# A change to a kernel

A Trainium2 kernel in raw Bass. Each change is traced through the code before it is run; then its result is given, and at the end why.

## The inputs

From the reference program:

~~~python
kernel_name = 'mk_gnn_ffn_d4_gnn_r32_7aec33'
~~~

The reference program's inputs, by name, type and shape:

~~~text
x: float32 [3125, 256]
src: int32 [53125]
dst: int32 [53125]
edge_attr_3: float32 [53125, 3]
edge_weight: float32 [53125]
L0_gnn_W_neigh: float32 [256, 256]
L0_gnn_W_self: float32 [256, 256]
L0_gnn_b_self: float32 [256]
L0_ffn_attention_mask: float32 [8, 1, 1, 128]
L0_ffn_wr: float32 [256, 1]
L0_ffn_br: float32 [1]
L0_ffn_w1: float32 [256, 1024]
L0_ffn_b1: float32 [1024]
L0_ffn_w2: float32 [1024, 256]
L0_ffn_b2: float32 [256]
L1_gnn_W: float32 [256, 256]
L1_gnn_a_src: float32 [8, 32]
L1_gnn_a_dst: float32 [8, 32]
L1_gnn_edge_W: float32 [256, 3]
L1_gnn_edge_b: float32 [256]
L1_gnn_bias: float32 [256]
L1_ffn_gate_w: float32 [256, 8]
L1_ffn_gate_b: float32 [8]
L1_ffn_w1: float32 [8, 256, 1024]
L1_ffn_b1: float32 [8, 1024]
L1_ffn_w2: float32 [8, 1024, 256]
L1_ffn_b2: float32 [8, 256]
L2_gnn_weight_l: float32 [256, 256]
L2_gnn_bias_l: float32 [256]
L2_gnn_weight_r: float32 [256, 256]
L2_gnn_bias_r: float32 [256]
L2_ffn_gamma: float32 [256]
L2_ffn_beta: float32 [256]
L2_ffn_Wr: float32 [256, 8]
L2_ffn_br: float32 [8]
L2_ffn_W1: float32 [8, 256, 512]
L2_ffn_b1: float32 [8, 512]
L2_ffn_W2: float32 [8, 512, 256]
L2_ffn_b2: float32 [8, 256]
L3_gnn_W1: float32 [256, 128]
L3_gnn_b1: float32 [128]
L3_gnn_W2: float32 [128, 256]
L3_gnn_b2: float32 [256]
L3_ffn_W1: float32 [256, 1024]
L3_ffn_b1: float32 [1024]
L3_ffn_Wg: float32 [1024, 8]
L3_ffn_bg: float32 [8]
L3_ffn_Wd: float32 [8, 1024, 256]
L3_ffn_bd: float32 [8, 256]
~~~

## The kernel

This version passes the check below. Parts that the changes do not touch are left out, as marked.

~~~python
import concourse.bass as bass
from concourse import mybir
from concourse.bass import ds
from contextlib import ExitStack
F32, I32, U32 = mybir.dt.float32, mybir.dt.int32, mybir.dt.uint32
ALU, ACT, AX = mybir.AluOpType, mybir.ActivationFunctionType, mybir.AxisListType
P = 128
NODES, D = 3125, 256
EDGES = 53125
NT = 26
ROWS = NT * P
FULL = NODES // P
REST = NODES - FULL * P
ET = 416
U = 16
H = U // 2
Q = 4
PARTS = U // Q
EPS = 1e-5
LN_FIRST = 12
BF16 = mybir.dt.bfloat16
ST = 25
SRC = ST * P
BANKS = 7
REGS = 32
CELLS = BANKS * 512
TC = ET // 4
# ... lines 28 to 30 left out
def tensors(nc, g, stack):
    def sb(name, shape, dt=F32):
        return stack.enter_context(nc.sbuf_tensor(g.tag + name, shape, dt))
    g.x = sb("x_nodes", [P, NT, D])
    g.xn = sb("xn_nodes", [P, NT, D])
    g.acc = sb("edge_sums", [P, NT, D])
# ... lines 37 to 41 left out
    g.window = sb("dst_window", [1, ET], I32)
    g.ident = sb("identity", [P, P])
    g.iota = sb("iota_row", [P, 2 * P])
    g.ones = sb("ones", [P, P])
    g.node_id = sb("node_id", [P, NT])
    g.eps = sb("eps", [P, 1])
    g.stats = sb("ln_stats", [P, NT, 6])
    g.mv = sb("ln_mean_var", [P, NT, 2])
    g.rstd = sb("ln_rstd", [P, NT])
# ... lines 51 to 55 left out
    g.weights = nc.dram_tensor("edge_weights", (CELLS * SRC, 1), F32).ap()
    g.weights_in = [nc.alloc_semaphore(f"weights_in{k}") for k in range(2)]
    g.ps = [stack.enter_context(nc.psum_tensor(f"bank{b}", [P, 512], F32)) for b in range(8)]
def load_graph(nc, g, a):
    with ExitStack() as stack:
        sem = lambda n: nc.alloc_semaphore(g.tag + n)
        x_cleared, x_loaded, idx_loaded = sem("x_cleared"), sem("x_loaded"), sem("idx_loaded")
        consts, ident0, win = sem("consts"), sem("ident_cleared"), sem("win_ready")
        win_sum, step = sem("win_sum"), sem("window_step")
        wi = stack.enter_context(nc.sbuf_tensor(g.tag + "window_tile", [1, ET], I32))
        df = stack.enter_context(nc.sbuf_tensor(g.tag + "dst_f", [P, ET], F32))
        block = stack.enter_context(nc.Block(g.tag + "load_graph"))
# ... lines 68 to 101 left out
        def _(pe):
            pe.wait_ge(win, 1)
            pe.wait_ge(consts, 7)
            nc.tensor.matmul(g.ps[0][:, 0:ET], g.ones[0:1, :], df[0:1, :], start=True, stop=True).then_inc(win_sum, 1)
# ... lines 106 to 119 left out
def layer_norm(nc, g, table, meanwhile=None):
    with ExitStack() as stack:
        sem = lambda n: nc.alloc_semaphore(g.tag + n)
        stat, aggr, root, inv, shifted, normed, scaled, stored = (sem("ln_" + n) for n in ("stat", "aggr", "root", "inv", "shifted", "normed", "scaled", "stored"))
        shift = stack.enter_context(nc.sbuf_tensor(g.tag + "ln_shift", [P, NT], F32))
        block = stack.enter_context(nc.Block(g.tag + "layer_norm"))
        halves, BY_ACT = ((0, LN_FIRST), (LN_FIRST, NT)), LN_FIRST + 4
        @block.vector
        def _(dve):
            def statistics(lo, hi):
                for t in range(lo, hi):
                    nc.vector.bn_stats(g.stats[:, t, :], g.x[:, t, :]).then_inc(stat, 1)
                dve.wait_ge(stat, hi)
                for t in range(lo, hi):
                    nc.vector.bn_aggr(g.mv[:, t, :], g.stats[:, t, :]).then_inc(aggr, 1)
# ... lines 135 to 150 left out
            def rooted(h):
                lo, hi = halves[h]
                act.wait_ge(aggr, hi)
                nc.scalar.activation(g.rstd[:, lo:hi], g.mv[:, lo:hi, 1], ACT.Sqrt, bias=g.eps[:, 0:1]).then_inc(root, 1)
            def normalize(lo, hi):
                for t in range(lo, hi):
                    nc.scalar.activation(g.xn[:, t, :], g.x[:, t, :], ACT.Identity, bias=shift[:, t:t + 1], scale=g.rstd[:, t:t + 1]).then_inc(scaled, 1)
# ... lines 158 to 189 left out
def turn_sums(nc, g, name, chunks, den_t=None, den=None):
    with ExitStack() as stack:
        turned, back = nc.alloc_semaphore(g.tag + name + "_turned"), [nc.alloc_semaphore(g.tag + name + f"_back{k}") for k in range(2)]
        block = stack.enter_context(nc.Block(g.tag + name + "_turn_sums"))
        W, acc = chunks * P, g.acc[:, :, :].rearrange("p t d -> p (t d)")
# ... lines 195 to 222 left out
def project(nc, g, name, weights, bias, width, stage, finish, chunks=2, meanwhile=None):
    K = len(weights)
    with ExitStack() as stack:
        sem = lambda n: nc.alloc_semaphore(g.tag + name + n)
        staged = [sem(f"_staged{k}") for k in range(K)]
        turned, lhs_ready, product, used = sem("_turned"), sem("_lhs_ready"), sem("_product"), sem("_used")
        rows = stack.enter_context(nc.sbuf_tensor(g.tag + name + "_rows", [P, 2, K, chunks * P], F32))
        lhs = stack.enter_context(nc.sbuf_tensor(g.tag + name + "_lhs", [P, 2, K * chunks * P], F32))
        block = stack.enter_context(nc.Block(g.tag + name))
# ... lines 232 to 237 left out
        def _(sp):
            if meanwhile is not None:
                meanwhile(sp)
        @block.gpsimd
        def _(pool):
            if any(who == "pool" for who, f in stage):
                with nc.gpsimd.Fori(0, NT // 2) as i:
                    for s in range(2):
                        staging(pool, "pool", 2 * i + s, s)
        @block.tensor
        def _(pe):
            pe.sem_inc(turned, 2)
            pe.sem_inc(product, 2)
            def turn(i):
# ... lines 252 to 260 left out
            def multiply(i):
# ... lines 262 to 304 left out
def load_weights(nc, g, name, pairs):
    with ExitStack() as stack:
        loaded = nc.alloc_semaphore(g.tag + name + "_loaded")
        block = stack.enter_context(nc.Block(g.tag + name + "_load"))
        @block.sync
        def _(sp):
            for dst, src in pairs:
                sp.dma_start(dst, src).then_inc(loaded, 16)
            sp.wait_ge(loaded, 16 * len(pairs))
def loads(nc, g, name, pairs):
    loaded = nc.alloc_semaphore(g.tag + name + "_loaded")
# ... lines 316 to 320 left out
def rows_in(w, c=P):
    return w.rearrange("(c p) n -> p c n", p=c)
def across(v):
    return v.rearrange("(o n) -> o n", o=1).to_broadcast([P, v.shape[0]])
def layer0_gnn(nc, g, a, table):
    with ExitStack() as stack:
        sb = lambda n, s: stack.enter_context(nc.sbuf_tensor(g.tag + n, s, F32))
        w_self, w_neigh, b_self, inv = sb("w_self", [P, 2, D]), sb("w_neigh", [P, 2, D]), sb("b_self", [1, D]), sb("inv_deg", [P, NT])
# ... lines 329 to 334 left out
def layer0_sums(nc, g, a, table, w_self, b_self, inv):
    key_rows = nc.dram_tensor("key_rows", (ET * P,), F32).ap()
    with ExitStack() as stack:
        sem = lambda n: nc.alloc_semaphore(g.tag + "sum_" + n)
        sb = lambda n, s, d=F32: stack.enter_context(nc.sbuf_tensor(g.tag + "sum_" + n, s, d))
        gathered = [sem(f"gathered{u}") for u in range(U)]
        spread = [sem(f"spread{k}") for k in range(2)]
        zeroed, weights_in, shared = sem("weights_zeroed"), sem("weights_in"), sem("shared")
        cleared, negated, far, hot, summed, added, rows_in_, row_key, stored, step, numbered, last_seen = (sem(n) for n in (
            "cleared", "negated", "far", "hot", "tile_summed", "tile_added", "rows_in", "row_key", "stored", "step", "numbered", "last_seen"))
        matched, counted, turned, lifted, product, used, done = (sem(n) for n in (
            "matched", "counted", "turned", "lifted", "product", "used", "done"))
        zeros = sb("zeros", [P, SRC // 2])
        edge_w, left, addends = sb("edge_w", [P, ET]), sb("edge_w_left", [P, ET]), sb("addends", [P, ET, 4], BF16)
# ... lines 349 to 357 left out
        block = stack.enter_context(nc.Block(g.tag + "sum_edges"))
# ... lines 359 to 389 left out
        def _(pe):
            def count(c):
# ... lines 392 to 400 left out
            def turn(n):
                if n >= 1:
                    pe.wait_ge(lifted, n)
                for c in range(2):
                    last = nc.tensor.transpose(g.ps[5][:, c * P:(c + 1) * P], g.xn[:, n, c * P:(c + 1) * P], g.ident[:, :])
                last.then_inc(turned, 1)
# ... lines 407 to 540 left out
def layer0_neighbours(nc, g, w_neigh, inv):
    with ExitStack() as stack:
        product, added = nc.alloc_semaphore(g.tag + "nb_product"), nc.alloc_semaphore(g.tag + "nb_added")
        block = stack.enter_context(nc.Block(g.tag + "neighbours"))
# ... lines 545 to 553 left out
        def _(dve):
            for t in range(NT):
                dve.wait_ge(product, t + 1)
                nc.vector.scalar_tensor_tensor(out=g.x[:, t, :], in0=g.ps[t % 8][:, 0:D], scalar=inv[:, t:t + 1], in1=g.x[:, t, :],
                                               op0=ALU.mult, op1=ALU.add).then_inc(added, 1)
            dve.wait_ge(added, NT)
def turn_nodes(nc, g, xnt):
    with ExitStack() as stack:
        turned, placed = nc.alloc_semaphore(g.tag + "turn_turned"), [nc.alloc_semaphore(g.tag + f"turn_placed{k}") for k in range(2)]
        block = stack.enter_context(nc.Block(g.tag + "turn_nodes"))
        placing = lambda t: (xnt[:, :, t * P:(t + 1) * P], g.ps[t % 4][:, 0:D].rearrange("p (c n) -> p c n", c=2))
        @block.tensor
        def _(pe):
            for t in range(NT):
                if t >= 4:
                    pe.wait_ge(placed[t % 2], (t - 4) // 2 + 1)
                nc.tensor.transpose(g.ps[t % 4][:, 0:P], g.xn[:, t, 0:P], g.ident[:, :])
                nc.tensor.transpose(g.ps[t % 4][:, P:D], g.xn[:, t, P:D], g.ident[:, :]).then_inc(turned, 1)
        @block.vector
        def _(dve):
            for t in range(0, NT, 2):
                dve.wait_ge(turned, t + 1)
                nc.vector.tensor_copy(*placing(t)).then_inc(placed[0], 1)
        @block.scalar
        def _(act):
            for t in range(1, NT, 2):
                act.wait_ge(turned, t + 1)
                nc.scalar.activation(*placing(t), ACT.Copy).then_inc(placed[1], 1)
# ... lines 582 to 586 left out
def layer0_ffn(nc, g, a, table):
    scratch = nc.dram_tensor("score_scratch", (ROWS,), F32).ap()
    with ExitStack() as stack:
        sb = lambda n, s: stack.enter_context(nc.sbuf_tensor(g.tag + n, s, F32))
# ... lines 591 to 598 left out
        with ExitStack() as s2:
            sem = lambda n: nc.alloc_semaphore(g.tag + "mod_" + n)
# ... lines 601 to 604 left out
            before = s2.enter_context(nc.sbuf_tensor(g.tag + "before", [P, P], F32))
            dot, scored, turned_scores, copied, stored, across_in = (sem(n) for n in ("dot", "scored", "turned_scores", "scores_copied", "scores_stored", "scores_across"))
# ... lines 607 to 610 left out
            def _(pool):
                nc.gpsimd.affine_select(out=before[:, :], in_=g.ones[:, :], compare_op=ALU.is_gt, fill=0.0, base=0,
                                        pattern=[[-1, P]], channel_multiplier=1).then_inc(passed, 1)
                for t in range(0, NT):
                    nc.gpsimd.tensor_tensor(g.x[:, ds(t, 1), :], g.x[:, ds(t, 1), :], g.xn[:, ds(t, 1), :], ALU.add).then_inc(passed, 1)
                place_weights(nc, g, pool, 0, PLACED[0])
            @block.sync
            def _(sp):
                sp.wait_ge(copied, 1)
                sp.dma_start(scratch.rearrange("(t p) -> t p", p=P), score_rows[:, :]).then_inc(stored, 16)
                sp.wait_ge(stored, 16)
                sp.dma_start(srow[:, :], across(scratch)).then_inc(across_in, 16)
            @block.tensor
            def _(pe):
                pe.wait_ge(scored, 1)
                nc.tensor.transpose(g.ps[6][0:NT, 0:P], scores[:, 0:NT], g.ident[:, :]).then_inc(turned_scores, 1)
# ... lines 627 to 644 left out
            def _(act):
# ... lines 646 to 648 left out
                for i in range(0, ROWS // G):
                    for f in range(NF):
# ... lines 651 to 653 left out
                        nc.scalar.activation(ht[:, f, :], g.ps[f % 4][:, 0:G], ACT.Gelu_apprx_tanh,
                                             bias=b1[:, f:f + 1]).then_inc(active, 1)
                    for s in range(2):
                        act.wait_ge(summed, 2 * i + s + 3)
                        nc.scalar.activation(g.acc[:, ds(2 * i + s, 1), :], g.ps[4 + s][:, 0:D], ACT.Copy).then_inc(used, 1)
            @block.vector
            def _(dve):
# ... lines 661 to 672 left out
                for t in range(FULL + 1):
                    for k, (lo, hi, op, to) in enumerate(((0, t * P, ALU.is_ge, ahead), (t * P, NODES, ALU.is_gt, above))):
                        if n >= 3:
                            dve.wait_ge(ranked, n - 2)
                        if hi > lo:
                            nc.vector.tensor_scalar(junk[:, k, lo:hi], srow[:, lo:hi], scores[:, t:t + 1], 0.0, op, ALU.add,
# ... lines 679 to 693 left out
                nc.vector.tensor_tensor(above[:, :], above[:, :], ahead[:, :], ALU.add).then_inc(selected, 1)
                dve.wait_ge(selected, 1)
                nc.vector.tensor_tensor(above[:, :], above[:, :], same[:, :], ALU.add).then_inc(selected, 1)
                dve.wait_ge(selected, 2)
                nc.vector.scalar_tensor_tensor(out=gate[:, :], in0=above[:, :], scalar=float(KEEP), in1=scores[:, :],
                                               op0=ALU.is_lt, op1=ALU.mult).then_inc(selected, 1)
                dve.wait_ge(selected, 3)
                dve.wait_ge(passed, NT + 1)
                dve.wait_ge(used, NT + 2)
                for t in range(0, NT):
                    nc.vector.scalar_tensor_tensor(out=g.x[:, ds(t, 1), :], in0=g.acc[:, ds(t, 1), :], scalar=gate[:, ds(t, 1)],
                                                   in1=g.x[:, ds(t, 1), :], op0=ALU.mult, op1=ALU.add)
HEADS, HD = 8, 32
ENC = 3 * 3 * 3 + 3
SLOPE = 0.2
CH = 16
CT = ET // CH
CE = CT * P
AW = HEADS + D + HEADS
def layer1_gnn(nc, g, a, table):
    htable = nc.dram_tensor("gat_rows", (ROWS, HEADS + D), F32).ap()
    kept = nc.dram_tensor("kept_rows", (ET // Q, P, Q, D), F32).ap()
    with ExitStack() as stack:
        sb = lambda n, s, d=F32: stack.enter_context(nc.sbuf_tensor(g.tag + n, s, d))
        alpha, bias = sb("alpha", [P, ET, HEADS]), sb("bias", [P, D])
        dst = g.acc[:, :, :].rearrange("p t d -> p (t d)")[:, 0:CE + 2].bitcast(I32)
        gat_features(nc, g, a, htable, kept, alpha, dst, bias)
# ... lines 721 to 749 stand in the diff
                for c in range(2):
                    v = blockd[:, c, :].rearrange("p (k h) -> p k h", k=2)
                    nc.gpsimd.affine_select(out=v, in_=v, compare_op=ALU.is_ge, fill=0.0, base=c * P,
                                            pattern=[[0, 2], [-HD, HEADS]], channel_multiplier=1).then_inc(masked, 1)
                pool.wait_ge(masked, 2)
                for c in range(2):
                    v = blockd[:, c, :].rearrange("p (k h) -> p k h", k=2)
                    nc.gpsimd.affine_select(out=v, in_=v, compare_op=ALU.is_ge, fill=0.0, base=HD - 1 - c * P,
# ... lines 758 to 832 stand in the diff
        gathered = [sem(f"gathered{u}") for u in range(U)]
        attrs = [sem(f"attrs{q}") for q in range(PARTS)]
        dst_loaded, put = sem("dst_chunks"), [sem(f"rows_put{q}") for q in range(PARTS)]
        hot, looked, encoded, relued, based, mixed, reduced = (sem(n) for n in (
            "hot", "looked_up", "encoded", "relued", "based", "mixed", "reduced"))
        sb = lambda n, s, d=F32: stack.enter_context(nc.sbuf_tensor(g.tag + "s_" + n, s, d))
        rows = sb("rows", [P, U, HEADS + D])
        dst, onehot_t = sb("dst_across", [P, PARTS, Q * P], I32), sb("onehot_t", [P, 4, 2, P])
        enc, mix, edge_attr = sb("enc", [P, 4, D]), sb("mix", [P, 4, D]), sb("edge_attr", [ENC, PARTS, Q * P], BF16)
        ones_set = sem("ones_set")
        base_score = g.acct[:, :, :].rearrange("p c n -> p (c n)")[:, 0:ET * HEADS].rearrange("p (t h) -> p t h", h=HEADS)
        block = stack.enter_context(nc.Block(g.tag + "edge_scores"))
        hflat = hs[:, :, :].rearrange("p t d -> p (t d)")
        @block.gpsimd
        def _(pool):
            for t in range(ET):
                if t >= U and t % Q == 0:
                    pool.wait_ge(put[t // Q % PARTS], 16 * (t // U))
                nc.gpsimd.indirect_dma_start(rows[:, t % U, :], None, htable,
                                             bass.IndirectOffsetOnAxis(ap=g.srcc[:, t:t + 1].bitcast(U32), axis=0)).then_inc(gathered[t % U], 16)
        @block.sync
        def _(sp):
            by_part = attr_parts.rearrange("i (k n) -> (i k) n", k=3)
            def keep(k):
                sp.wait_ge(based, Q * (k + 1))
                q = k % PARTS
                sp.dma_start(kept[k], rows[:, q * Q:(q + 1) * Q, HEADS:HEADS + D]).then_inc(put[q], 16)
            sp.wait_ge(ones_set, 1)
            for k in range(ET // Q):
# ... lines 862 to 868 left out
                if 8 <= k < 8 + 4 * CH and k % 4 == 0:
                    c = k // 4 - 2
                    sp.dma_start(dst_chunks[c * HEADS:(c + 1) * HEADS, :],
                                 a.dst_row[c * CE:c * CE + CE + 2].rearrange("(o n) -> o n", o=1).to_broadcast([HEADS, CE + 2])).then_inc(dst_loaded, 16)
# ... lines 873 to 878 left out
        def _(pe):
            window = [nc.tensor.alloc_register(g.tag + f"pe_window{u}") for u in range(REGS)]
            for t in range(ET):
                if t % REGS == 0:
                    nc.tensor.reg_load(window, g.window[0:1, t:t + REGS])
# ... lines 884 to 898 left out
        def _(act):
            for t in range(ET):
                act.wait_ge(encoded, t + 1)
                if t >= 4:
                    act.wait_ge(mixed, t - 3)
                nc.scalar.activation(enc[:, t % 4, :], g.ps[t % 4][:, 0:D], ACT.Relu).then_inc(relued, 1)
        @block.vector
        def _(dve):
            nc.vector.memset(edge_attr[:, :, :], 1.0).then_inc(ones_set, 1)
            def build(t):
# ... lines 909 to 912 left out
                nc.vector.tensor_tensor(onehot_t[:, t % 4, :, :], dst[:, t // Q % PARTS, t % Q * P:(t % Q + 1) * P].unsqueeze(1).to_broadcast([P, 2, P]),
                                        ids[:, t, :].unsqueeze(2).to_broadcast([P, 2, P]), ALU.is_equal).then_inc(hot, 1)
            def use(t):
# ... lines 916 to 921 left out
                nc.vector.tensor_tensor(base_score[:, t:t + 1, :], g.ps[4 + t % 4][:, D:D + HEADS].unsqueeze(1),
                                        rows[:, t % U, 0:HEADS].unsqueeze(1), ALU.add).then_inc(based, 1)
# ... lines 924 to 939 left out
            nc.vector.tensor_tensor(alpha[:, :, :], alpha[:, :, :], base_score, ALU.add).then_inc(reduced, 1)
            dve.wait_ge(reduced, ET + 1)
def edge_softmax(nc, g, alpha, dst):
# ... lines 943 to 945 left out
    with ExitStack() as stack:
        sem = lambda n: nc.alloc_semaphore(g.tag + "m_" + n)
        sb = lambda n, s, d=F32: stack.enter_context(nc.sbuf_tensor(g.tag + n, s, d))
        turned, placed, step, diff, ends, wide, expd, shared, back, home = (sem(n) for n in (
# ... lines 950 to 954 left out
        dist, same, before = sb("dist", [P, P], I32), sb("same_head", [P, P], I32), sb("chunk_mask", [P, 2, P])
        cand, cand2, carry, same_f, dist_f = sb("cand", [P, 2, P]), sb("cand2", [P, 2, P]), sb("carry", [P, 2]), sb("same_f", [P, P]), sb("dist_f", [P, P])
        goes_on = sb("goes_on", [P, 2, P])
        block = stack.enter_context(nc.Block(g.tag + "edge_softmax"))
        groups = [(q, min(4, CT - q)) for q in range(0, CT, 4)]
        @block.gpsimd
        def _(pool):
            nc.gpsimd.iota(dist[:, :], [[-1, P]], base=0, channel_multiplier=1).then_inc(diff, 1)
            place_weights(nc, g, pool, PLACED[0], PLACED[1])
        @block.tensor
        def _(pe):
            pe.wait_ge(ends, 1)
            for k, (q, m) in enumerate(groups):
                if k >= 4:
                    pe.wait_ge(placed, k - 3)
# ... lines 970 to 1001 left out
        def _(dve):
            count = [0]
            def done(ins):
                count[0] += 1
                ins.then_inc(step, 1)
                dve.wait_ge(step, count[0])
# ... lines 1008 to 1075 left out
RG = 6
def weighted_sum(nc, g, kept, weight, bias):
    with ExitStack() as stack:
        sem = lambda n: nc.alloc_semaphore(g.tag + "w_" + n)
        sb = lambda n, s, d=F32: stack.enter_context(nc.sbuf_tensor(g.tag + "w_" + n, s, d))
        loaded = [sem(f"loaded{k}") for k in range(RG)]
        weighed, summed, added, cleared, negated, far, hot, blank, zeroed, biased, turned, raised = (sem(n) for n in (
            "weighed", "summed", "added", "cleared", "negated", "far", "hot", "blank", "counts_zeroed", "biased", "turned", "raised"))
# ... lines 1084 to 1086 left out
        block = stack.enter_context(nc.Block(g.tag + "weighted_sum"))
# ... lines 1088 to 1100 left out
        def _(pool):
            nc.gpsimd.memset(no_edges[:, :], 0.0).then_inc(blank, 1)
            for t in range(ST):
                nc.gpsimd.tensor_tensor(g.x[:, t, :], g.x[:, t, :], bias[:, :], ALU.add).then_inc(biased, 1)
            place_weights(nc, g, pool, PLACED[1], ET)
# ... lines 1106 to 1169 left out
def route(nc, g, name, logits, picks, capacity, slots, r, clear, meanwhile=None):
    with ExitStack() as stack:
        sem = lambda n: nc.alloc_semaphore(g.tag + name + n)
        sb = lambda n, s, d=F32: stack.enter_context(nc.sbuf_tensor(g.tag + name + n, s, d))
        step, masks, counted, shifted, expd, zeroed, zero = (sem(n) for n in (
# ... lines 1175 to 1179 left out
        tmp, rest, every, cum, totals, incl = sb("_tmp", wide), sb("_rest", wide), sb("_every", wide), sb("_cum", wide), sb("_totals", wide), sb("_incl", wide)
# ... lines 1181 to 1183 left out
        block = stack.enter_context(nc.Block(g.tag + name))
# ... lines 1185 to 1206 left out
        def _(pe):
            pe.wait_ge(counted, 1)
            nc.tensor.matmul(g.ps[0][:, 0:NT * E], upto[:, :], every[:, :, :].rearrange("p t e -> p (t e)"), start=True, stop=True)
            nc.tensor.matmul(g.ps[1][:, 0:NT * E], g.ones[:, :], every[:, :, :].rearrange("p t e -> p (t e)"), start=True, stop=True).then_inc(counted, 1)
        @block.scalar
        def _(act):
            act.wait_ge(shifted, 1)
            if picks == 1:
                nc.scalar.activation(expt[:, :, :], tmp[:, :, :], ACT.Exp).then_inc(expd, 1)
            else:
                nc.scalar.activation(z[:, :], z[:, :], ACT.Exp).then_inc(expd, 1)
        @block.vector
        def _(dve):
            count = [0]
            def done(ins):
                count[0] += 1
                ins.then_inc(step, 1)
                dve.wait_ge(step, count[0])
# ... lines 1225 to 1297 left out
    sb = lambda n, s, d=F32: stack.enter_context(nc.sbuf_tensor(g.tag + name + n, s, d))
# ... lines 1299 to 1316 left out
        block = stack.enter_context(nc.Block(g.tag + name + "_send"))
        @block.gpsimd
        def _(pool):
            send(nc, pool, r, picks, src, sent)
            pool.wait_ge(sent, 16 * NT * picks)
def collect_rows(nc, g, name, r, picks, out, guard=False):
    S, G = 8, 4
    with ExitStack() as stack:
        sem = lambda n: nc.alloc_semaphore(g.tag + name + n)
# ... lines 1326 to 1328 left out
        block = stack.enter_context(nc.Block(g.tag + name + "_collect"))
# ... lines 1330 to 1344 left out
        def _(dve):
            count = [0]
            def done(ins):
                count[0] += 1
                ins.then_inc(step, 1)
                dve.wait_ge(step, count[0])
# ... lines 1351 to 1380 left out
def layer1_ffn(nc, g, a, table):
    with ExitStack() as stack:
        sb = lambda n, s, d=F32: stack.enter_context(nc.sbuf_tensor(g.tag + n, s, d))
# ... lines 1384 to 1391 left out
        with ExitStack() as s2:
            sem = lambda n: nc.alloc_semaphore(g.tag + "e_" + n)
            sb2 = lambda n, s: s2.enter_context(nc.sbuf_tensor(g.tag + "e_" + n, s, F32))
# ... lines 1395 to 1397 left out
                sem(n) for n in ("turned", "xt_ready", "hidden", "active", "product", "copied", "freed"))
# ... lines 1399 to 1500 left out
            def _(pool):
                send(nc, pool, r, 1, g.xn, sent)
                place_counts(nc, g, pool, 0, COUNTED)
# ... lines 1504 to 1509 left out
        sem = lambda n: nc.alloc_semaphore(g.tag + "again_" + n)
        stat, aggr, root, inv, normed, scaled = (sem(n) for n in ("stat", "aggr", "root", "inv", "normed", "scaled"))
        block = stack.enter_context(nc.Block(g.tag + "norm_again"))
# ... lines 1513 to 1532 left out
        def _(act):
            act.wait_ge(aggr, NT)
            nc.scalar.activation(g.rstd[:, :], g.mv[:, :, 1], ACT.Sqrt, bias=g.eps[:, 0:1]).then_inc(root, 1)
# ... lines 1536 to 1547 left out
def layer2_ffn(nc, g, a, table):
    with ExitStack() as stack:
        sb = lambda n, s, d=F32: stack.enter_context(nc.sbuf_tensor(g.tag + n, s, d))
# ... lines 1551 to 1568 left out
        with ExitStack() as s2:
            sem = lambda n: nc.alloc_semaphore(g.tag + "e_" + n)
            IN, OUT = 8, 4
# ... lines 1572 to 1702 left out
        sb = lambda n, s, d=F32: stack.enter_context(nc.sbuf_tensor(g.tag + n, s, d))
# ... lines 1704 to 1722 left out
                def _(sp):
                    experts_in(sp)
# ... lines 1725 to 1770 left out
            def _(sp):
                for i in range(0, T3 // 2):
                    sp.wait_ge(turned, i + 1)
                    sp.dma_start(rows[:, :, :], r.sorted[ds(2 * i * P, 2 * P), :].rearrange("(r p) d -> p r d", p=P)).then_inc(loaded, 16)
# ... lines 1775 to 1846 left out
            def _(pool):
                store_tiles(nc, pool, T3 // 2, r.result, y, copied, stored, freed)
# ... lines 1849 to 1853 left out
        sem = lambda n: nc.alloc_semaphore(g.tag + "b_" + n)
        sb = lambda n, s, d=F32: stack.enter_context(nc.sbuf_tensor(g.tag + "b_" + n, s, d))
        loaded = [sem(f"loaded{k}") for k in range(S)]
        stored, listed, fetched, used, done, lifted, numbered, biased = (sem(n) for n in (
            "rows_stored", "listed", "fetched", "used", "done", "lifted", "numbered", "biased"))
        weights, extra, idx = sb("weights", [P, S, half]), sb("extra", [P, WT - whole, D]), sb("idx", [P, WT - whole, 2], I32)
        block = stack.enter_context(nc.Block(g.tag + "weighted_products"))
        by_row = g.weights.rearrange("(r n) o -> r (n o)", n=SRC)
        first = a.dst_row[1:1 + ET * P].rearrange("(t n) -> t n", n=P)[:, 0:2]
        rest = NODES - whole * P
# ... lines 1864 to 1916 left out
        def _(dve):
            nc.vector.tensor_tensor(bias[:, 0, :], bias[:, 0, :], bias[:, 1, :], ALU.add).then_inc(biased, 1)
            dve.wait_ge(biased, 1)
            nc.vector.tensor_tensor(g.x[:, 0:ST, :], g.x[:, 0:ST, :], bias[:, 0, :].unsqueeze(1).to_broadcast([P, ST, D]), ALU.add).then_inc(biased, 1)
            dve.wait_ge(biased, 2)
def layer2_sums(nc, g, wl, wr):
    with ExitStack() as stack:
        turned, placed, product, added = (nc.alloc_semaphore(g.tag + "o_" + n) for n in ("turned", "placed", "product", "added"))
        xnt = stack.enter_context(nc.sbuf_tensor(g.tag + "o_xnt", [P, 4, 2, P], F32))
        block = stack.enter_context(nc.Block(g.tag + "layer2_sums"))
# ... lines 1927 to 1929 left out
            def turn(t):
                if t >= 4:
                    pe.wait_ge(placed, t - 3)
                for c in range(2):
                    last = nc.tensor.transpose(g.ps[t % 4][:, c * P:(c + 1) * P], g.xn[:, t, c * P:(c + 1) * P], g.ident[:, :])
                last.then_inc(turned, 1)
# ... lines 1936 to 1950 left out
        def _(act):
            for t in range(ST):
                act.wait_ge(turned, t + 1)
                if t >= 4:
                    act.wait_ge(product, t - 3)
                nc.scalar.activation(xnt[:, t % 4, :, :], g.ps[t % 4][:, 0:D].rearrange("p (c n) -> p c n", c=2), ACT.Copy).then_inc(placed, 1)
        @block.vector
        def _(dve):
            for t in range(ST):
                dve.wait_ge(product, t + 1)
                nc.vector.tensor_tensor(g.x[:, t, :], g.x[:, t, :], g.ps[4 + t % 4][:, 0:D], ALU.add).then_inc(added, 1)
            dve.wait_ge(added, ST)
def layer2_gnn(nc, g, a, table):
    with ExitStack() as stack:
        sb = lambda n, s: stack.enter_context(nc.sbuf_tensor(g.tag + n, s, F32))
        wl, wr, bias = sb("wl", [P, 2, D]), sb("wr", [P, 2, D]), sb("bias", [P, 2, D])
# ... lines 1967 to 1971 left out
def split_rows(nc, g, name, rows, parts):
    with ExitStack() as stack:
        cut, left = nc.alloc_semaphore(g.tag + name + "_cut"), nc.alloc_semaphore(g.tag + name + "_left")
        rest = stack.enter_context(nc.sbuf_tensor(g.tag + name + "_rest", [P, ST // 5, 5 * C3], F32))
        block = stack.enter_context(nc.Block(g.tag + name))
# ... lines 1977 to 1979 left out
        def _(act):
            for c in range(N):
                nc.scalar.activation(at(0, c), rows[:, c * n:(c + 1) * n], ACT.Copy).then_inc(cut, 1)
            for c in range(N):
                act.wait_ge(left, c + 1)
                nc.scalar.activation(at(1, c), rest[:, c, :], ACT.Copy).then_inc(cut, 1)
# ... lines 1986 to 1994 left out
def count_products(nc, g, name, parts, owners, out, own=None, ready=None, before=None, beside=None):
    S = 5
    with ExitStack() as stack:
        sem = lambda n: nc.alloc_semaphore(g.tag + name + n)
        sb = lambda n, s, d=F32: stack.enter_context(nc.sbuf_tensor(g.tag + name + n, s, d))
        loaded = [sem(f"_loaded{k}") for k in range(S)]
        used, lifted, turned, cut, left, done, out_ready = (sem(n) for n in (
            "_used", "_lifted", "_turned", "_cut", "_left", "_done", "_out_ready"))
# ... lines 2003 to 2060 left out
        def _(pool):
            if beside is not None:
                beside(pool)
# ... lines 2064 to 2084 left out
        def _(pe):
            for t in range(ST):
                last = nc.tensor.transpose(g.ps[t // 4][:, t % 4 * P:(t % 4 + 1) * P], out[:, t * P:(t + 1) * P], g.ident[:, :])
                if t % 4 == 3 or t == ST - 1:
                    last.then_inc(turned, 1)
        @block.scalar
        def _(act):
            for b in range(BANKS):
                lo, hi = span(b)
                act.wait_ge(shifted, b + 1)
                nc.scalar.activation(hs[:, lo:hi], hs[:, lo:hi], ACT.Relu).then_inc(relued, 1)
            act.wait_ge(relued, BANKS)
# ... lines 2097 to 2122 left out
            def _(pool):
                nc.gpsimd.iota(nodes, [[1, SRC]], base=0, channel_multiplier=0, allow_small_or_imprecise_dtypes=True).then_inc(listed, 1)
                pool.wait_ge(listed, 1)
            @block.scalar
            def _(act):
                nc.scalar.activation(dinv[:, :], g.deg[:, :], ACT.Sqrt, bias=g.ones[:, 0:1]).then_inc(rooted, 1)
# ... lines 2129 to 2159 left out
            def _(pe):
                for t in range(ST):
                    if t >= 8:
                        pe.wait_ge(placed, t - 7)
                    nc.tensor.matmul(g.ps[t % 8][:, 0:D], out[:, t * P:(t + 1) * P], w2[:, :], start=True, stop=True).then_inc(product, 1)
            @block.vector
            def _(dve):
                for t in range(ST):
                    dve.wait_ge(product, t + 1)
                    nc.vector.scalar_tensor_tensor(out=g.x[:, t, :], in0=g.ps[t % 8][:, 0:D], scalar=dinv[:, t:t + 1], in1=g.x[:, t, :],
                                                   op0=ALU.mult, op1=ALU.add).then_inc(placed, 1)
                dve.wait_ge(placed, ST)
# ... lines 2172 to 2176 left out
        def _(sp):
            sp.dma_start(out[0:FULL * P, :].rearrange("(t p) d -> p t d", p=P), src[:, 0:FULL, :]).then_inc(stored, 16)
            sp.dma_start(out[FULL * P:NODES, :], src[0:REST, FULL, :]).then_inc(stored, 16)
            sp.wait_ge(stored, 32)
# ... lines 2181 to 2240 left out
~~~

## The check

Each version is built for the chip and then run in the instruction-level simulator with its race detector on. The run must end, and the outputs must be finite and agree with the reference within bounds. A version can fail by a data race, a semaphore race, a deadlock, NaN or inf, wrong values, a read of memory that it has not written, or a refusal by the build. The simulator fills memory that was never written with NaN and refuses most reads of bytes that still belong to an earlier tile.

## Change 1, to the kernel above

~~~diff
--- before.py
+++ after.py
@@ -721,29 +721,56 @@
         edge_softmax(nc, g, alpha, dst)
         weighted_sum(nc, g, kept, alpha, bias)
 def gat_features(nc, g, a, htable, kept, alpha, dst_chunks, bias):
+    parts = nc.dram_tensor("attr_parts", (3, 3 * ET * P), BF16).ap()
+    w_parts = nc.dram_tensor("edge_w_parts", (3, 4, D), BF16).ap()
     with ExitStack() as stack:
         sb = lambda n, s, d=F32: stack.enter_context(nc.sbuf_tensor(g.tag + n, s, d))
-        wt, w, acol, blockd = sb("w_t", [P, 2, AW]), sb("w", [P, 2, D]), sb("a_cols", [P, 4]), sb("a_blocks", [P, 2, 2 * HEADS])
-        hs = sb("h_nodes", [P, NT, AW])
-        edge_w, w_rows = sb("edge_w", [4, D]), sb("edge_w_rows", [ENC, D], BF16)
-        layer_norm(nc, g, None, loads(nc, g, "gat", [(wt[:, :, HEADS:HEADS + D], rows_in(a.l1g_w_t)), (w[:, :, :], rows_in(a.l1g_w)),
-                                    (acol[:, 0:2], a.l1g_a_src_cols), (acol[:, 2:4], a.l1g_a_dst_cols),
-                                    (edge_w[0:3, :], a.l1g_edge_w_t), (edge_w[3:4, :], a.l1g_edge_b), (bias[:, :], across(a.l1g_bias))]))
+        hs, w_rows = sb("h_nodes", [P, NT, AW]), sb("edge_w_rows", [ENC, D], BF16)
+        ids = g.acc[:, :, :].rearrange("p t d -> p (t d)")[:, CE + 2:CE + 2 + 2 * ET].rearrange("p (t k) -> p t k", k=2)
         with ExitStack() as s2:
-            sem = lambda n: nc.alloc_semaphore(g.tag + n)
-            spread, masked, folded, placed = sem("a_spread"), sem("a_masked"), sem("a_folded"), sem("a_placed")
-            block = s2.enter_context(nc.Block(g.tag + "fold_scores"))
-            @block.vector
-            def _(dve):
-                for c in range(2):
-                    for k in range(2):
-                        nc.vector.tensor_scalar(blockd[:, c, k * HEADS:(k + 1) * HEADS], g.ones[:, 0:HEADS],
-                                                acol[:, 2 * k + c:2 * k + c + 1], None, ALU.mult).then_inc(spread, 1)
-                dve.wait_ge(folded, 1)
-                for c in range(2):
-                    nc.vector.tensor_copy(wt[:, c, 0:HEADS], g.ps[c][:, 0:HEADS]).then_inc(placed, 1)
-                    nc.vector.tensor_copy(wt[:, c, HEADS + D:AW], g.ps[c][:, HEADS:2 * HEADS]).then_inc(placed, 1)
-                dve.wait_ge(placed, 4)
+            sem = lambda n: nc.alloc_semaphore(g.tag + "f_" + n)
+            sb2 = lambda n, s, d=F32: s2.enter_context(nc.sbuf_tensor(g.tag + "f_" + n, s, d))
+            loaded, edge_w_in, attr_in, w_stored, w_placed, parts_stored, rows_stored = (sem(n) for n in (
+                "loaded", "edge_w_in", "attr_in", "w_parts_stored", "w_rows_placed", "parts_stored", "rows_stored"))
+            stat, aggr, root, inv, shifted, by_dve, by_act = (sem(n) for n in ("stat", "aggr", "root", "inv", "shifted", "normed_dve", "normed_act"))
+            spread, masked, folded, widened, turned, lhs_ready, product, evicted = (sem(n) for n in (
+                "spread", "masked", "folded", "widened", "turned", "lhs_ready", "product", "evicted"))
+            w_split_step, attr_step, cast, across_, listed = (sem(n) for n in ("w_split_step", "attr_step", "window_cast", "window_across", "listed"))
+            wt, w, acol, blockd = sb2("w_t", [P, 2, AW]), sb2("w", [P, 2, D]), sb2("a_cols", [P, 4]), sb2("a_blocks", [P, 2, 2 * HEADS])
+            shift, lhs, window_f = sb2("ln_shift", [P, NT]), sb2("lhs", [P, 4, D]), sb2("window_f", [1, ET])
+            n = 3 * ET
+            attr, rest, split = sb2("attr", [P, n]), sb2("rest", [P, n]), sb2("split", [P, 3, n], BF16)
+            edge_w, w_rest, w_split = sb2("edge_w", [4, D]), sb2("w_rest", [4, D]), sb2("w_split", [4, 3, D], BF16)
+            block = s2.enter_context(nc.Block(g.tag + "gat_front"))
+            halves, BY_ACT, EARLY = ((0, LN_FIRST), (LN_FIRST, NT)), LN_FIRST + 4, 4
+            STORES = [(t, min(t + 4, NT)) for t in range(0, NT, 4)]
+            @block.sync
+            def _(sp):
+                sp.dma_start(acol[:, 0:2], a.l1g_a_src_cols).then_inc(loaded, 16)
+                sp.dma_start(acol[:, 2:4], a.l1g_a_dst_cols).then_inc(loaded, 16)
+                sp.dma_start(w[:, :, :], rows_in(a.l1g_w)).then_inc(loaded, 16)
+                sp.dma_start(wt[:, :, HEADS:HEADS + D], rows_in(a.l1g_w_t)).then_inc(loaded, 16)
+                sp.dma_start(edge_w[0:3, :], a.l1g_edge_w_t).then_inc(edge_w_in, 16)
+                sp.dma_start(edge_w[3:4, :], a.l1g_edge_b).then_inc(edge_w_in, 16)
+                sp.dma_start(attr[:, :], a.edge_attr_flat).then_inc(attr_in, 16)
+                sp.dma_start(bias[:, :], across(a.l1g_bias)).then_inc(parts_stored, 16)
+                sp.wait_ge(w_split_step, 5)
+                sp.dma_start(w_parts.rearrange("j k d -> k j d"), w_split[:, :, :]).then_inc(w_stored, 16)
+                sp.wait_ge(w_stored, 16)
+                for j in range(3):
+                    for i in range(3):
+                        sp.dma_start(w_rows[9 * j + 3 * i:9 * j + 3 * i + 3, :], w_parts[j, 0:3, :]).then_inc(w_placed, 16)
+                sp.dma_start(w_rows[27:ENC, :], w_parts[:, 3, :]).then_inc(w_placed, 16)
+                by_tile = htable.rearrange("(t p) d -> p t d", p=P)
+                for k, (lo, hi) in enumerate(STORES):
+                    sp.wait_ge(evicted, hi)
+                    sp.dma_start(by_tile[:, lo:hi, :], hs[:, lo:hi, 0:HEADS + D]).then_inc(rows_stored, 16)
+                    if k == 3:
+                        sp.wait_ge(attr_step, 5)
+                        sp.dma_start(parts.rearrange("i (p n) -> p i n", p=P), split[:, :, :]).then_inc(parts_stored, 16)
+                sp.wait_ge(w_placed, 160)
+                sp.wait_ge(parts_stored, 32)
+                sp.wait_ge(rows_stored, 16 * len(STORES))
             @block.gpsimd
             def _(pool):
                 pool.wait_ge(spread, 4)
@@ -758,75 +785,120 @@
                                             pattern=[[0, 2], [HD, HEADS]], channel_multiplier=-1).then_inc(masked, 1)
             @block.tensor
             def _(pe):
+                pe.wait_ge(cast, 1)
+                nc.tensor.matmul(g.ps[7][:, 0:ET], g.ones[0:1, :], window_f[0:1, :], start=True, stop=True).then_inc(across_, 1)
                 pe.wait_ge(masked, 4)
                 for m in range(2):
                     for c in range(2):
-                        last = nc.tensor.matmul(g.ps[m][:, 0:2 * HEADS], w[:, c, m * P:(m + 1) * P], blockd[:, c, :],
+                        last = nc.tensor.matmul(g.ps[5 + m][:, 0:2 * HEADS], w[:, c, m * P:(m + 1) * P], blockd[:, c, :],
                                                 start=(c == 0), stop=(c == 1))
                 last.then_inc(folded, 1)
-        project(nc, g, "gat_h", [wt], None, AW,
-                [("pool", lambda out, t: nc.gpsimd.tensor_copy(out, g.xn[:, ds(t, 1), :]))],
-                lambda dve, bank, t, s: nc.vector.tensor_copy(hs[:, ds(t, 1), :], bank))
-        with ExitStack() as s2:
-            stored = nc.alloc_semaphore(g.tag + "h_stored")
-            block = s2.enter_context(nc.Block(g.tag + "store_h"))
-            @block.sync
-            def _(sp):
-                sp.dma_start(htable.rearrange("(t p) d -> p t d", p=P), hs[:, :, 0:HEADS + D]).then_inc(stored, 16)
-                sp.wait_ge(stored, 16)
-        ids = g.acc[:, :, :].rearrange("p t d -> p (t d)")[:, CE + 2:CE + 2 + 2 * ET].rearrange("p (t k) -> p t k", k=2)
-        attr_parts = split_encoding(nc, g, a, edge_w, w_rows, ids)
-        edge_scores(nc, g, hs, a, attr_parts, w_rows, htable, kept, alpha, dst_chunks, ids)
-def split_encoding(nc, g, a, edge_w, w_rows, ids):
-    parts = nc.dram_tensor("attr_parts", (3, 3 * ET * P), BF16).ap()
-    w_parts = nc.dram_tensor("edge_w_parts", (3, 4, D), BF16).ap()
-    with ExitStack() as stack:
-        sb = lambda n, s, d=F32: stack.enter_context(nc.sbuf_tensor(g.tag + "x_" + n, s, d))
-        step, loaded, stored, placed, cast, across_, listed = (nc.alloc_semaphore(g.tag + "x_" + n) for n in (
-            "step", "loaded", "stored", "placed", "window_cast", "window_across", "listed"))
-        window_f = sb("window_f", [1, ET])
-        n = 3 * ET
-        attr, rest, split = sb("attr", [P, n]), sb("rest", [P, n]), sb("split", [P, 3, n], BF16)
-        w_rest, w_split = sb("w_rest", [4, D]), sb("w_split", [4, 3, D], BF16)
-        block = stack.enter_context(nc.Block(g.tag + "split_encoding"))
-        @block.sync
-        def _(sp):
-            sp.dma_start(attr[:, :], a.edge_attr_flat).then_inc(loaded, 16)
-            sp.wait_ge(step, 10)
-            sp.dma_start(w_parts.rearrange("j k d -> k j d"), w_split[:, :, :]).then_inc(stored, 16)
-            sp.dma_start(parts.rearrange("i (p n) -> p i n", p=P), split[:, :, :]).then_inc(stored, 16)
-            sp.wait_ge(stored, 32)
-            for j in range(3):
-                for i in range(3):
-                    sp.dma_start(w_rows[9 * j + 3 * i:9 * j + 3 * i + 3, :], w_parts[j, 0:3, :]).then_inc(placed, 16)
-            sp.dma_start(w_rows[27:ENC, :], w_parts[:, 3, :]).then_inc(placed, 16)
-            sp.wait_ge(placed, 160)
-        @block.tensor
-        def _(pe):
-            pe.wait_ge(cast, 1)
-            nc.tensor.matmul(g.ps[0][:, 0:ET], g.ones[0:1, :], window_f[0:1, :], start=True, stop=True).then_inc(across_, 1)
-        @block.vector
-        def _(dve):
-            nc.vector.tensor_copy(window_f[:, :], g.window[:, :]).then_inc(cast, 1)
-            count = [0]
-            def done(ins):
-                count[0] += 1
-                ins.then_inc(step, 1)
-                dve.wait_ge(step, count[0])
-            def three(v, rest, out):
-                done(nc.vector.tensor_copy(out(0), v))
-                done(nc.vector.tensor_tensor(rest, v, out(0), ALU.subtract))
-                done(nc.vector.tensor_copy(out(1), rest))
-                done(nc.vector.tensor_tensor(rest, rest, out(1), ALU.subtract))
-                done(nc.vector.tensor_copy(out(2), rest))
-            three(edge_w[:, :], w_rest[:, :], lambda k: w_split[:, k, :])
-            dve.wait_ge(loaded, 16)
-            three(attr[:, :], rest[:, :], lambda k: split[:, k, :])
-            dve.wait_ge(across_, 1)
-            for k in range(2):
-                nc.vector.tensor_scalar(ids[:, :, k], g.ps[0][:, 0:ET], float(P), g.node_id[:, k:k + 1], ALU.mult, ALU.add).then_inc(listed, 1)
-            dve.wait_ge(listed, 2)
-    return parts
+                def turn(t):
+                    if t < BY_ACT:
+                        pe.wait_ge(by_act, t + 1)
+                    else:
+                        pe.wait_ge(by_dve, t - BY_ACT + 1)
+                    if t >= 2:
+                        pe.wait_ge(lhs_ready, t - 1)
+                    for c in range(2):
+                        last = nc.tensor.transpose(g.ps[t % 2][:, c * P:(c + 1) * P], g.xn[:, t, c * P:(c + 1) * P], g.ident[:, :])
+                    last.then_inc(turned, 1)
+                def multiply(t):
+                    if t == 0:
+                        pe.wait_ge(widened, 4)
+                    if t >= 3:
+                        pe.wait_ge(evicted, t - 2)
+                    pe.wait_ge(lhs_ready, t + 1)
+                    for c in range(2):
+                        last = nc.tensor.matmul(g.ps[2 + t % 3][:, 0:AW], lhs[:, t % 4, c * P:(c + 1) * P], wt[:, c, :], start=(c == 0), stop=(c == 1))
+                    last.then_inc(product, 1)
+                turn(0)
+                for t in range(NT):
+                    if t + 1 < NT:
+                        turn(t + 1)
+                    multiply(t)
+            @block.scalar
+            def _(act):
+                def rooted(h):
+                    lo, hi = halves[h]
+                    act.wait_ge(aggr, hi)
+                    nc.scalar.activation(g.rstd[:, lo:hi], g.mv[:, lo:hi, 1], ACT.Sqrt, bias=g.eps[:, 0:1]).then_inc(root, 1)
+                def normalize(lo, hi):
+                    for t in range(lo, hi):
+                        nc.scalar.activation(g.xn[:, t, :], g.x[:, t, :], ACT.Identity, bias=shift[:, t:t + 1], scale=g.rstd[:, t:t + 1]).then_inc(by_act, 1)
+                def take(t):
+                    act.wait_ge(turned, t + 1)
+                    if t >= 4:
+                        act.wait_ge(product, t - 3)
+                    nc.scalar.activation(lhs[:, t % 4, :], g.ps[t % 2][:, 0:D], ACT.Copy).then_inc(lhs_ready, 1)
+                rooted(0)
+                act.wait_ge(shifted, 1)
+                normalize(0, 4)
+                for t in range(EARLY):
+                    normalize(t + 4, t + 5)
+                    take(t)
+                normalize(EARLY + 4, LN_FIRST)
+                rooted(1)
+                act.wait_ge(shifted, 2)
+                normalize(LN_FIRST, BY_ACT)
+                for t in range(EARLY, NT):
+                    take(t)
+            @block.vector
+            def _(dve):
+                nc.vector.tensor_copy(window_f[:, :], g.window[:, :]).then_inc(cast, 1)
+                def statistics(lo, hi):
+                    for t in range(lo, hi):
+                        nc.vector.bn_stats(g.stats[:, t, :], g.x[:, t, :]).then_inc(stat, 1)
+                    dve.wait_ge(stat, hi)
+                    for t in range(lo, hi):
+                        nc.vector.bn_aggr(g.mv[:, t, :], g.stats[:, t, :]).then_inc(aggr, 1)
+                def invert(h):
+                    lo, hi = halves[h]
+                    dve.wait_ge(root, h + 1)
+                    nc.vector.reciprocal(g.rstd[:, lo:hi], g.rstd[:, lo:hi]).then_inc(inv, 1)
+                    dve.wait_ge(inv, h + 1)
+                    nc.vector.scalar_tensor_tensor(out=shift[:, lo:hi], in0=g.mv[:, lo:hi, 0], scalar=-1.0, in1=g.rstd[:, lo:hi],
+                                                   op0=ALU.mult, op1=ALU.mult).then_inc(shifted, 1)
+                def three(step, k, v, rest, out):
+                    if k:
+                        dve.wait_ge(step, k)
+                    if k % 2:
+                        nc.vector.tensor_tensor(rest, v if k == 1 else rest, out(k // 2), ALU.subtract).then_inc(step, 1)
+                    else:
+                        nc.vector.tensor_copy(out(k // 2), rest if k else v).then_inc(step, 1)
+                def evict(t):
+                    dve.wait_ge(product, t + 1)
+                    nc.vector.tensor_copy(hs[:, t, :], g.ps[2 + t % 3][:, 0:AW]).then_inc(evicted, 1)
+                statistics(0, LN_FIRST)
+                dve.wait_ge(loaded, 64)
+                for c in range(2):
+                    for k in range(2):
+                        nc.vector.tensor_scalar(blockd[:, c, k * HEADS:(k + 1) * HEADS], g.ones[:, 0:HEADS],
+                                                acol[:, 2 * k + c:2 * k + c + 1], None, ALU.mult).then_inc(spread, 1)
+                invert(0)
+                statistics(LN_FIRST, NT)
+                dve.wait_ge(folded, 1)
+                for c in range(2):
+                    nc.vector.tensor_copy(wt[:, c, 0:HEADS], g.ps[5 + c][:, 0:HEADS]).then_inc(widened, 1)
+                    nc.vector.tensor_copy(wt[:, c, HEADS + D:AW], g.ps[5 + c][:, HEADS:2 * HEADS]).then_inc(widened, 1)
+                invert(1)
+                for t in range(BY_ACT, NT):
+                    nc.vector.tensor_scalar(g.xn[:, t, :], g.x[:, t, :], g.mv[:, t, 0:1], g.rstd[:, t:t + 1],
+                                            ALU.subtract, ALU.mult).then_inc(by_dve, 1)
+                dve.wait_ge(edge_w_in, 32)
+                dve.wait_ge(attr_in, 16)
+                dve.wait_ge(across_, 1)
+                for t in range(NT):
+                    evict(t)
+                    if t < 5:
+                        three(w_split_step, t, edge_w[:, :], w_rest[:, :], lambda k: w_split[:, k, :])
+                    if 5 <= t < 15 and t % 2:
+                        three(attr_step, t // 2 - 2, attr[:, :], rest[:, :], lambda k: split[:, k, :])
+                    if t in (18, 20):
+                        nc.vector.tensor_scalar(ids[:, :, (t - 18) // 2], g.ps[7][:, 0:ET], float(P), g.node_id[:, (t - 18) // 2:(t - 18) // 2 + 1],
+                                                ALU.mult, ALU.add).then_inc(listed, 1)
+                dve.wait_ge(listed, 2)
+        edge_scores(nc, g, hs, a, parts, w_rows, htable, kept, alpha, dst_chunks, ids)
 def edge_scores(nc, g, hs, a, attr_parts, w_rows, htable, kept, alpha, dst_chunks, ids):
     with ExitStack() as stack:
         sem = lambda n: nc.alloc_semaphore(g.tag + "s_" + n)
~~~

### Trace

1. Hunk by hunk:
 - `gat_features` allocates `parts` and `w_parts`, keeps `hs` and `w_rows`, defines `ids` early, and puts everything else in `s2`. It drops `layer_norm` with its `loads`, the block "fold_scores", `project`, "store_h" and `split_encoding`.
 - sync: eight loads, the `w_parts` round trip, seven stores of `hs`, one of `split`.
 - gpsimd: unchanged, on `spread` and `masked`.
 - tensor: window matmul in bank 7, fold in banks 5 and 6, `turn` in banks 0 and 1, `multiply` in banks 2 to 4.
 - scalar: Sqrt, normalization of tiles 0 to 15, `take` into `lhs` (4 slots).
 - vector: statistics, `blockd`, widening, tiles 16 to 25, `evict`, the two splits, `ids`.

2. Space. The new scope holds, per partition: `attr` 4992, `rest` 4992, `split` 7488, `lhs` 4096, `wt` 2176, `w` 2048, `window_f` 1664, `w_split` 1536, `edge_w` and `w_rest` 2048, and about 250 for the small tiles, near 31300 bytes. After it closes, `edge_scores` takes `rows` 16896, `dst` 8192 and four tiles of 4096, 41472 bytes, beside the same `hs` and `w_rows`. It formerly did so with `wt`, `w` and `edge_w` still live, so the peak there falls. Semaphores: 7+7+8+5 = 27 replace 8+1+4+7+1 plus at least 5 of `project`, so no real growth.

3. Who writes `w`, `wt` and `acol` before they are read? Four DMAs increment `loaded`, and DVE waits for the full 64 before `spread`. Pool waits for `spread` 4, and PE waits for `masked` 4, two selects then two more. So PE's read of `w` follows the loads by that chain. `multiply(0)` waits for `widened` 4, which also follows `loaded`. The copies write columns 0:8 and 264:272, outside the DMA's 8:264.

4. Layer norm on DVE and ACT. `statistics(0, 12)` gives `stat` 12 and `aggr` 12; `rooted(0)` waits for 12 and raises `root` to 1. `invert(0)` waits for it, raises `inv` to 1, waits, then writes `shift[:, 0:12]` and raises `shifted` to 1. Could `aggr` 12 be met by later increments? The second statistics stand behind the `root` wait, so no. The second half ends at `aggr` 26, `root` 2, `inv` 2, `shifted` 2. DVE's `tensor_scalar` over tiles 16 to 25 reads `rstd` after `inv` 2, and `mv` after `aggr` 26 by way of `root`. The same-engine statistic hazard that the Trainium skill's Vector engine page describes is therefore covered by waits.

5. Turning. `turn(t)` waits for `by_act` t+1 when t < 16. ACT writes 0:4, then 4 to 7 one by one, 8:12 and 12:16, in tile order. `turn(16)` waits for `by_dve` 1 and `turn(25)` for 10, and DVE gives ten. Bank t%2: `turn(2)` waits for `lhs_ready` 1, which is `take(0)` finished; `turn(25)` waits for 24, which is `take(23)`. ACT and PE are never in one bank together.

6. `lhs` and product banks. `take(4)` reuses slot 0 after `product` 1; `take(25)` reuses slot 1 after `product` 22, which is `multiply(21)`. `multiply(3)` reuses bank 2 after `evicted` 1; `multiply(25)` waits for 23, tile 22, and 25%3 = 22%3 = 1, so the same bank 3. AW = 272 fp32 is 1088 bytes, within one 2 KiB bank. Each bank holds one open group.

7. Can the engines lock up? PE's order is window, fold, turn 0, turn 1, multiply 0, turn 2, and so on. ACT in `take(2)` needs `turned` 3, behind `multiply(0)`, which needs `widened` 4. DVE reaches widening after `root` 1, the second statistics and `folded`; none needs a `take`. `take(3)` needs `turn(3)`, behind `multiply(1)`, which needs no eviction. ACT then goes to `rooted(1)`, whose `aggr` 26 came before widening, and DVE's `invert(1)` gets `root` 2. PE meanwhile may stop in `multiply(3)` for `evicted` 1. DVE normalizes tiles 16 to 25, passes its DMA waits (issued before any SP wait) and `across_` 1, and evicts tile 0 on `product` 1. `turn(5)` follows `multiply(3)`, and `take(4)` needs only `turned` 5 from before it. The cycle does not close, and the steady state moves on.

8. Splits. `w_split` runs k = t = 0 to 4: copy, subtract, copy, subtract, copy, each waiting for `step` k, the same five operations as before. `attr` runs at t = 5, 7, 9, 11, 13, with t//2−2 = 0, 1, 2, 3, 4; t = 15 is excluded. Total 5 each, what SP waits for. `edge_w` is covered by `edge_w_in` 32 and `attr` by `attr_in` 16.

9. SP. It waits for `w_split_step` 5, which DVE reaches at t = 4 without depending on SP. `w_stored` 16 precedes the reads of `w_parts`, as the Trainium skill's DMA page asks for a DMA reading what another wrote. Ten placements give `w_placed` 160. Stores cover (0,4) through (24,26), each after `evicted` hi; the last waits for 26. At k == 3, `evicted` 16 comes after t = 13, so `attr_step` 5 is met. `parts_stored` 32 counts the bias load and the split store, and only the full sum is awaited.

10. `ids`. At t = 18 and 20 columns 0 and 1 are written from bank 7 after `across_` 1; PE does not touch bank 7 again. They lie at 3330 to 4161 of `g.acc`'s 6656, clear of `dst_chunks`, and no new access uses `g.acc` otherwise. `window_f` is written before `cast` 1, which PE awaits.

11. What is still in flight at the block's end? `evicted` 26 is awaited by SP, `lhs_ready` 26 by PE, `product` 26 by DVE, `listed` 2 by DVE, and `w_placed`, `parts_stored` and `rows_stored` in full by SP. The dropped end waits lose nothing. The omitted part of `layer_norm` with `table` None is not printed; the printed half has the same arithmetic for ACT tiles.

12. Weighing: no race, cycle or unwritten read appears. The riskiest new access is the reuse of the two turn banks and three product banks while ACT and DVE drain them, closed by `pe.wait_ge(lhs_ready, t - 1)` and `pe.wait_ge(evicted, t - 2)`. The version is expected to pass.

Verdict before the run: it passes the check (chance of passing: 88 in 100).

### Result

The version passed the check. It also gave the right result on a Trainium2 chip.

## Why change 1 passed

A near version deadlocked:

~~~text
DeadlockException: Deadlock detected!
simulate(): machine quiescent with 17 timeline(s) still parked — deadlock:
  core 0 I-13863: parked on SemWait { wait: SyncWait { sync_type: semaphore, id: 134, ant_name: Some("layer1_gnn_f_w_split_step"), wait_mode: sem_ge_imm, wait_value: Some(5), wait_reg: None }, receive_overhead_ns: 0 }
  core 0 I-13940: parked on SemWait { wait: SyncWait { sync_type: semaphore, id: 133, ant_name: Some("layer1_gnn_f_evicted"), wait_mode: sem_ge_imm, wait_value: Some(1), wait_reg: None }, receive_overhead_ns: 12 }
[cut]
~~~

From that version to this one:

~~~diff
--- before.py
+++ after.py
@@ -743,5 +743,5 @@
             edge_w, w_rest, w_split = sb2("edge_w", [4, D]), sb2("w_rest", [4, D]), sb2("w_split", [4, 3, D], BF16)
             block = s2.enter_context(nc.Block(g.tag + "gat_front"))
-            halves, BY_ACT = ((0, LN_FIRST), (LN_FIRST, NT)), LN_FIRST + 4
+            halves, BY_ACT, EARLY = ((0, LN_FIRST), (LN_FIRST, NT)), LN_FIRST + 4, 4
             STORES = [(t, min(t + 4, NT)) for t in range(0, NT, 4)]
             @block.sync
@@ -835,11 +835,12 @@
                 act.wait_ge(shifted, 1)
                 normalize(0, 4)
-                for t in range(0, LN_FIRST - 4):
+                for t in range(EARLY):
                     normalize(t + 4, t + 5)
                     take(t)
+                normalize(EARLY + 4, LN_FIRST)
                 rooted(1)
                 act.wait_ge(shifted, 2)
                 normalize(LN_FIRST, BY_ACT)
-                for t in range(LN_FIRST - 4, NT):
+                for t in range(EARLY, NT):
                     take(t)
             @block.vector
~~~

The place most easily broken is ACT's early run of `take`, before `rooted(1)`. `take(t)` waits for `turned` t+1. PE issues `turn(4)`, then `multiply(3)`, then `turn(5)`, and `multiply(3)` waits for `evicted` 1. DVE reaches `evict(0)` only after `invert(1)`, which waits for `root` 2 from `rooted(1)`.

Here `for t in range(EARLY):` with `EARLY` 4 stops at `take(3)`, which needs `turned` 4. PE gives that before `multiply(3)`, so `rooted(1)` runs and the chain opens.

The near version used `range(0, LN_FIRST - 4)`, that is `take(0)` to `take(7)`, before `rooted(1)`. `take(5)` needs `turned` 6, behind `multiply(3)`. The ring is ACT on `turned`, PE on `evicted`, DVE on `root`. The message prints the wait for `evicted` 1, which fits `multiply(3)`, and a wait for `w_split_step` 5. The latter is SP's, a consequence, since those increments sit inside DVE's evict loop. The ACT and DVE waits are in the cut part, so those two links are likely, from the code. The deciding rule, in-order issue on each engine with waits that must be met from outside, comes from the code and agrees with the message.

The trace in hindsight. The forecast was right. Step 7 decided it: it noted that PE may stop in `multiply(3)` for `evicted` 1, that `turn(5)` follows it, and that `take(4)` needs only `turned` 5. It placed `rooted(1)` after `take(3)` and so opened the chain. Step 12 named the bank reuse as the riskiest access, while the near version's run shows the order of ACT's early takes to be the sensitive spot; the waits quoted there are still correct. Step 11 touched the left-out part of `layer_norm`, and nothing rested on it. The result settles the space sum of step 2 for the build and the absence of a lock-up; the chip's right result is reported separately from the simulator pass.

To carry over. When one engine's in-order stream mixes early pipeline stages with work that another engine needs before it can drain that pipeline, count how many stages can finish before the first drain, and check that the early loop stops within that count.
